# Gated cross-attention block followed by a gated RWKV-style channel-mix feed-forward

A Trainium2 kernel in raw Bass, and a series of changes to it. Each change is traced through the code, then its result is given.

The kernel walks `BLOCKS` blocks of 512 tokens and overlaps block `i`'s attention with block `i - 1`'s feed-forward and block `i + 1`'s queries and score maxima. Most fp32 operands are split into a high and a low part, and `product` sums the three products listed in `PRODUCTS` in one PSUM bank. The scalar engine makes high parts and activations; the vector engine and GpSimd make low parts, layer-norm statistics, residuals and differences; the sync engine issues the DMAs. PSUM banks such as `s_bank`, `g_bank`, `d_bank` and `o_bank` are reused by several stages. All order between engines comes from counting semaphores, whose awaited values are mostly computed from the block, tile and chunk indices.

## The inputs

The reference program's inputs, by name, type and shape:

~~~text
x: float32 [4, 2048, 512]
ctx_1024: float32 [4, 154, 512]
g_xattn: float32 [1]
g_ffn: float32 [1]
L0_xattn_Wq: float32 [512, 512]
L0_xattn_Wk: float32 [512, 512]
L0_xattn_Wv: float32 [512, 512]
L0_xattn_Wo: float32 [512, 512]
L0_ffn_W_r: float32 [512, 512]
L0_ffn_W_k: float32 [512, 512]
L0_ffn_W_v: float32 [512, 512]
L0_ffn_mu_r: float32 [512]
L0_ffn_mu_k: float32 [512]
~~~

## The kernel

This version passes the check below. Parts that the changes do not touch are left out, as marked.

~~~python
from contextlib import ExitStack
import concourse.bass as bass
from concourse import mybir
F32 = mybir.dt.float32
F32R = mybir.dt.float32r
F16 = mybir.dt.float16
ALU = mybir.AluOpType
ACT = mybir.ActivationFunctionType
AX = mybir.AxisListType
HI, LO = 0, 1
PRODUCTS = ((HI, HI), (HI, LO), (LO, HI))
def flamingo_block(nc, x, ctx_columns, g_xattn, g_ffn, Wq, Wk, Wv, Wo, W_r, W_k, W_v, mu_r, mu_k, out):
    B, T, D = x.shape
    H = 16
    DH = D // H
    P = 128
    C = D // P
    G = H // 4
    N = 512
    TT = N // P
    BLOCKS = B * T // N
    PER_BATCH = T // N
    S = 154
    TAIL = 32
    OVER = P + TAIL - S
    SCALE = float(DH) ** -0.5
    EPS = 1e-5
# ... lines 28 to 30 left out
    k_scratch = nc.dram_tensor("k_scratch", [B, P, 2, G, P], F32, kind="Internal").ap()
    kt_scratch = nc.dram_tensor("kt_scratch", [P, 2, G, B * TAIL], F32, kind="Internal").ap()
    v_scratch = nc.dram_tensor("v_scratch", [B, P, 2, D], F16, kind="Internal").ap()
    vt_scratch = nc.dram_tensor("vt_scratch", [B, TAIL, 2, D], F16, kind="Internal").ap()
    with ExitStack() as ctx:
        def sb(name, shape, dt):
            return ctx.enter_context(nc.sbuf_tensor(name, shape, dt))
        def psum(name):
            return ctx.enter_context(nc.psum_tensor(name, [P, 512], F32))
        def sem(name):
            return ctx.enter_context(nc.semaphore(name))
        def as_loaded(name):
            with nc.sbuf_tensor(f"{name}_loaded", [P, 2, C, N], F32) as whole:
                return whole[:, LO, :, :]
        def parts(name):
            return as_loaded(name), sb(name, [P, 2, C, N], F32R)
        (WqT_loaded, WqT), (WoT_loaded, WoT), (WrT_loaded, WrT), (WkT2_loaded, WkT2), (WvT2_loaded, WvT2) = (
# ... lines 48 to 51 left out
        with nc.sbuf_tensor("x2_before", [P, C * N], F32), nc.sbuf_tensor("x2", [P, C, N + 1], F32) as x2:
# ... lines 53 to 72 left out
        negsel = sb("negsel", [P, G, P], F32R)
        mask = sb("mask", [P, 1], F32)
        minus_half = sb("minus_half", [P, 1], F32)
        flag = sb("flag", [P, BLOCKS], F32)
        carry = sb("carry", [P, C], F32)
        mu = sb("mu", [P, 2, C], F32)
        gate = sb("gate", [P, 4], F32)
        gate_tanh = sb("gate_tanh", [P, 2], F32)
        stats = sb("stats", [P, 2, TT, 6], F32)
        mv = sb("mv", [P, 2, TT, 2], F32)
        ve = sb("ve", [P, 2, TT], F32)
        rstd = sb("rstd", [P, 2, TT], F32)
        nm = sb("nm", [P, 2, TT], F32)
        nb = sb("nb", [P, 2, TT], F32)
        eps = sb("eps", [P, 1], F32)
        recip = sb("recip", [P, N // 32], F32)
        k2 = (place[:, 0, :], place[:, 1, :])
        th = (place[:, 4, :], place[:, 2, :])
        kept = place[:, 3, :]
# ... lines 92 to 137 left out
        av_done = sem("av_done")
        d_turned, recip_ready, recip_spread, attn32_ready = (
            sem(n) for n in ("d_turned", "recip_ready", "recip_spread", "attn32_ready"))
        attn_hi, attn_lo = sem("attn_hi"), sem("attn_lo")
        wo_done, x1_ready = sem("wo_done"), sem("x1_ready")
        x2_done, x2_ready = sem("x2_done"), sem("x2_ready")
        x2_first, carry_ready = sem("x2_first"), sem("carry_ready")
        diff_ready = sem("diff_ready")
        xn2_last, x2_half = sem("xn2_last"), sem("x2_half")
        diff_last = [sem("diff_last01"), sem("diff_last23")]
        xk_mixed, xk_hi = sem("xk_mixed"), sem("xk_hi")
        xr_mixed, xr_hi = sem("xr_mixed"), sem("xr_hi")
        xk_lo, xr_lo = sem("xk_lo"), sem("xr_lo")
        k_done, k2_ready, k2_hi, k2_lo = (sem(n) for n in ("k_done", "k2_ready", "k2_hi", "k2_lo"))
        relu_ready = [sem("relu01_ready"), sem("relu23_ready")]
        out_last = sem("out_last")
        r_done, th_ready, v_done, u_ready, out_ready = (sem(n) for n in ("r_done", "th_ready", "v_done", "u_ready", "out_ready"))
        SCORE_UNITS = G * 5
        score_bank = [s_bank[n % 4] for _ in range(G) for n in range(5)]
        ROUNDS = [[(g, t) for t in range(3)] for g in range(3)] + [[(g, 3) for g in range(3)], [(3, t) for t in range(3)], [(3, 3)]]
        MAX_UNITS = 4 * len(ROUNDS)
        LAST = BLOCKS - 1
# ... lines 160 to 163 left out
        xr_bank = [d_bank, d_bank, o_bank, d_bank]
        K_BANK = R_BANK = V_BANK = WO_BANK = [g_bank[n] for n in (0, 1, 0, 1)]
        HALF = N // 2
        K_END = s_bank[0:2] + s_bank[3:4] + g_bank[0:1]
        R_END = [g_bank[1], d_bank, g_bank[1], d_bank]
        V_END = [s_bank[2], o_bank, s_bank[0], s_bank[1]]
        V3_END = s_bank[2]
        MIX_END = [s_bank[2], o_bank]
        X2_END = [o_bank, d_bank, d_bank, d_bank]
        Q_BANK = [g_bank[n] for n in (1, 0, 1, 0)]
        K_LOADS, V_LOADS, FIRST_TAILS = 7, 5, 5
        early = ((Wk, buf1, buf1_loaded), (Wq, WqT, WqT_loaded), (Wv, buf2, buf2_loaded))
        late = ((Wo, WoT, WoT_loaded), (W_k, WkT2, WkT2_loaded), (W_v, WvT2, WvT2_loaded), (W_r, WrT, WrT_loaded))
        weights = early + late
        gate_of = {len(early): gate[:, 2:3], len(early) + 2: gate[:, 3:4]}
        EARLY_UNITS, ALL_UNITS = C * len(early), C * len(weights)
        def units(n):
            return range(C * n, C * n + C)
        ctx_loaded_at, ctx_parts = (buf3_loaded, xnT_loaded), (buf3, xnT)
        TILES, FIRST_TILE = (2, 3), (0, 2)
        KV = [(0, "k", g) for g in range(G)] + [(0, "v", m) for m in range(2)] + [
            (1, "k", 0), (1, "k", 1), (1, "v", 0), (1, "k", 2), (1, "v", 1), (1, "k", 3), (1, "v", 2)]
        KV_UNITS, FIRST_LATER = len(KV), G + 2
        LATER_STORES = [16 * (B - 1) if kind == "k" else 16 for _, kind, _ in KV[G + 2:]]
# ... lines 188 to 190 left out
        def v_stage(m):
            return place[:, (4, 7, 6)[m], :].bitcast(F16).rearrange("p (s n) -> p s n", s=2)
# ... lines 193 to 197 left out
        def kv_product(u):
            return kv_bank[u][:, 0:P * TILES[KV[u][0]]] if KV[u][1] == "k" else kv_bank[u][:, :]
        def w_part(u, part):
            return weights[u // C][1][:, part, u % C, :]
        def w_loaded(u):
            return weights[u // C][2][:, u % C, :]
        block = ctx.enter_context(nc.Block())
        def half(h):
            return slice(HALF * h, HALF * h + HALF)
        def halves(h):
            return LAST * C + C * h
        def wait_relu(eng, i, c):
            eng.wait_ge(relu_ready[c // 2], 2 * i + c % 2 + 1)
        def later(eng, semaphore, value):
            if not isinstance(value, int) or value > 0:
                eng.wait_ge(semaphore, value)
        @block.sync
        def _(sp):
            def load_weight(u, signal):
                sp.dma_start(w_loaded(u), weights[u // C][0][P * (u % C):P * (u % C) + P, :]).then_inc(signal, 16)
# ... lines 218 to 227 left out
            def store_first_keys():
                sp.dma_start(kt_scratch, first_keys[:, :, :, 0:P].bitcast(F32)).then_inc(k_stored, 16)
                sp.dma_start(k_scratch[0], first_keys[:, :, :, P:2 * P].bitcast(F32)).then_inc(k_stored, 16)
# ... lines 231 to 237 left out
            def store_first_values():
                sp.dma_start(vt_scratch.rearrange("b r s n -> (b r) s n"), v_stage(0)).then_inc(v_stored, 16)
                sp.dma_start(v_scratch[0], v_stage(1)).then_inc(v_stored, 16)
# ... lines 241 to 250 left out
            def load_xa(i, t):
                sp.dma_start(xa[:, t, :], x_tiles[i, t]).then_inc(xa_loaded[t], 16)
            def load_x1(i, t):
                sp.dma_start(x1[:, t, :], x_tiles[i, t]).then_inc(x1_loaded[t], 16)
# ... lines 255 to 270 left out
            def store_out(i, t):
                sp.wait_ge(out_ready, i * TT + t + 1)
                sp.dma_start(out_tiles[i, t], x1[:, t, :] if t < TT - 1 else kept).then_inc(out_stored[t], 16)
# ... lines 274 to 299 left out
            def step(i, ffn, pre):
                if pre:
                    sp.wait_ge(xT_done, (i + 1) * TT)
                    sp.wait_ge(q_lo, (i + 1) * G)
                    load_xa(i + 1, 2)
                    load_xa(i + 1, 3)
                    load_xa(i + 1, 1)
                    load_xa(i + 1, 0)
                if ffn:
                    sp.wait_ge(x1_kept, 16 * i)
                    load_x1(i, TT - 1)
                    store_out(i - 1, 0)
                    store_out(i - 1, 1)
                    sp.wait_ge(out_stored[0], 16 * i)
                    sp.wait_ge(out_stored[1], 16 * i)
                    load_x1(i, 1)
                    load_x1(i, 0)
                else:
                    load_first_values()
                    store_first_values()
                    sp.wait_ge(k_stored, 32)
                    sp.wait_ge(k_loaded, 16 * (K_LOADS - FIRST_TAILS))
                    sp.wait_ge(first_tails, FIRST_TAILS)
                    for t in range(TT):
                        load_x1(i, t)
                    for n in range(7):
                        store_later(n)
                    for n in range(7):
                        sp.wait_ge(later_stored[n], LATER_STORES[n])
                if pre:
                    load_keys(i + 1)
                if ffn:
                    store_out(i - 1, 2)
                    sp.wait_ge(out_stored[2], 16 * i)
                    load_x1(i, 2)
                if pre:
                    load_values(i + 1)
                if ffn:
                    store_out(i - 1, TT - 1)
                keep_x1(i)
# ... lines 340 to 347 left out
            for t in range(TT):
                sp.wait_ge(out_stored[t], 16 * BLOCKS)
        @block.gpsimd
        def _(pool):
# ... lines 352 to 378 left out
            pool.wait_ge(ident_ready, 1)
            link(nc.gpsimd.memset(flag[:, 0:BLOCKS:PER_BATCH], 0.0))
            link(nc.gpsimd.memset(carry[:, :], 0.0))
            link(nc.gpsimd.memset(mm[:, :, :], 0.0))
            link(nc.gpsimd.memset(k_tail[:].bitcast(F32), 0.0))
            nc.gpsimd.memset(v_tail[:, :, :, :, :], 0.0).then_inc(consts_ready, 1)
            def norm(which, i, t):
                n = i * TT + t + 1
                last = which == 1 and t == TT - 1
                pool.wait_ge(mean_ready[which], 2 * n)
                nc.gpsimd.tensor_tensor(ve[:, which, t:t + 1], mv[:, which, t, 1:2], eps[:, :], ALU.add).then_inc(var_eps_ready[which], 1)
                pool.wait_ge(var_eps_ready[which], n)
                nc.gpsimd.tensor_tensor(rstd[:, which, t:t + 1], ve[:, which, t:t + 1], minus_half[:, :], ALU.pow).then_inc(rstd_ready[which], 1)
                if last:
                    return
                pool.wait_ge(rstd_ready[which], n)
                nc.gpsimd.tensor_tensor(nb[:, which, t:t + 1], nm[:, which, t:t + 1], rstd[:, which, t:t + 1], ALU.mult).then_inc(norm_ready[which], 1)
            def first_column(i):
                later(pool, r_done, i * TT)
                later(pool, carry_ready, i)
                nc.gpsimd.tensor_tensor(x2[:, :, 0], carry[:, :], flag[:, bass.ds(i, 1)].to_broadcast([P, C]), ALU.mult).then_inc(x2_first, 1)
            def difference(i, t):
                pool.wait_ge(x2_ready, i * TT + t + 1)
# ... lines 402 to 404 left out
                tokens, before = slice(1 + P * t, 1 + P * t + P), slice(P * t, P * t + P)
                nc.gpsimd.tensor_tensor(diff[:, :, before], x2[:, :, tokens], x2[:, :, before], ALU.subtract).then_inc(diff_ready, 1)
            def q_low(i, g):
                pool.wait_ge(q_copied, i * G + g + 1)
                nc.gpsimd.tensor_tensor(buf4[:, LO, g, :], q32[g], buf4[:, HI, g, :].bitcast(F32), ALU.subtract).then_inc(q_lo, 1)
            def k2_square(i, c):
                wait_relu(pool, i, c)
                nc.gpsimd.tensor_tensor(k2[c % 2], k2[c % 2], k2[c % 2], ALU.mult).then_inc(k2_ready, 1)
            def k2_low(i, c):
                pool.wait_ge(k2_hi, i * C + c + 1)
                nc.gpsimd.tensor_tensor(buf1[:, LO, c, :], k2[c % 2], buf1[:, HI, c, :].bitcast(F32), ALU.subtract).then_inc(k2_lo, 1)
            def attn_low(i, g):
                pool.wait_ge(attn_hi, i * G + g + 1)
                nc.gpsimd.tensor_tensor(buf3[:, LO, g, :], attn32, buf3[:, HI, g, :].bitcast(F32), ALU.subtract).then_inc(attn_lo, 1)
            def output(i, t):
                if t == TT - 1:
                    pool.wait_ge(x1_kept, 16 * (i + 1))
                pool.wait_ge(u_ready, i * TT + t + 2)
                rows = x1[:, t, :] if t < TT - 1 else kept
                nc.gpsimd.tensor_tensor(rows, th[t % 2], rows, ALU.add).then_inc(out_ready, 1)
            def k2_parts(i):
                for c in range(C):
# ... lines 427 to 434 left out
            def weight_low(some):
                for u in some:
                    pool.wait_ge(w_hi, u + 1)
                    nc.gpsimd.tensor_tensor(w_part(u, LO), w_loaded(u), w_part(u, HI).bitcast(F32), ALU.subtract).then_inc(w_lo_pool, 1)
# ... lines 439 to 461 left out
            def step(i, ffn, pre):
                if ffn:
                    k2_parts(i - 1)
                if pre:
                    norm(0, i + 1, 0)
                    norm(0, i + 1, 1)
                for g in range(1, G):
                    attn_low(i, g - 1)
                    if ffn:
                        output(i - 1, g - 1)
                    if pre:
                        for t in ((2, 3), (), ())[g - 1]:
                            norm(0, i + 1, t)
                attn_low(i, G - 1)
                if pre:
                    for g in range(G - 1):
                        q_low(i + 1, g)
                if not ffn:
                    pool.wait_ge(kv_done, KV_UNITS)
                    for n in range(7):
                        pool.wait_ge(later_stored[n], LATER_STORES[n])
                first_column(i)
                if not pre:
                    return
                norm(1, i, 0)
                norm(1, i, 1)
                difference(i, 0)
                norm(1, i, 2)
                difference(i, 1)
                norm(1, i, 3)
                difference(i, 2)
                pool.wait_ge(xk_mixed, (i + 1) * C)
                q_low(i + 1, 3)
                if ffn:
                    output(i - 1, TT - 1)
# ... lines 497 to 520 left out
        def _(act):
            def high(dst, src, done):
                nc.scalar.activation(dst, src, ACT.Copy).then_inc(done, 1)
# ... lines 524 to 563 left out
            def norm2(i, t, pre):
                if t >= 2:
                    act.wait_ge(x2_done, i * TT + t - 1)
                elif pre:
                    act.wait_ge(xT_done, (i + 1) * TT + t + 1)
                act.wait_ge(norm_ready[1], i * (TT - 1) + t + 1)
                nc.scalar.activation(xn2[t % 2], x1[:, t, :], ACT.Identity, bias=nb[:, 1, t:t + 1],
                                     scale=rstd[:, 1, t:t + 1]).then_inc(xn2_ready, 1)
# ... lines 572 to 586 left out
            def q_split(i, g, loop):
                q_high(i, g, loop)
                q_copy(i, g, loop)
            def k2_high(i, c):
                act.wait_ge(k2_ready, i * C + c + 1)
                high(buf1[:, HI, c, :], k2[c % 2], k2_hi)
# ... lines 593 to 611 left out
            def attn_high(i, g):
                act.wait_ge(attn32_ready, i * G + g + 1)
                high(buf3[:, HI, g, :], attn32, attn_hi)
# ... lines 615 to 623 left out
            def mix_high(i, dst, c, src, mixed_ready, hi_ready):
                act.wait_ge(mixed_ready, i * C + c + 1)
                high(dst[:, HI, c, :], src[c][:, :], hi_ready)
            def xr_high(i, c):
                mix_high(i, buf2, c, xr_bank, xr_mixed, xr_hi)
            def xk_high(i, c):
                mix_high(i, buf3, c, xk_bank, xk_mixed, xk_hi)
            def mT_copy(i):
                act.wait_ge(mT_done, i + 1)
                high(mT[:, :], mT_bank[:, :], mT_ready)
# ... lines 634 to 639 left out
            def weight_highs(some):
                for u in some:
                    weight_high(u)
# ... lines 643 to 728 left out
            def end_k_high(h, c):
                end_high(xk_end, h, c, xk_mixed, xk_hi)
            def end_r_high(h, c):
                end_high(xr_end, h, c, xr_mixed, xr_hi)
            def end_relu(h, c):
                act.wait_ge(k_done, halves(h) + c + 1)
                if h:
                    act.wait_ge(k2_lo, halves(0) + c + 1)
                nc.scalar.activation(k2_end[c], K_END[c][:, half(h)], ACT.Relu).then_inc(relu_ready[0], 1)
            def end_k2_high(h, c):
                act.wait_ge(k2_ready, halves(h) + c + 1)
                high(buf1[:, HI, c, half(h)], k2_end[c], k2_hi)
            def end_tanh(t):
                act.wait_ge(r_done, LAST * TT + t + 1)
                nc.scalar.activation(th_end[t], R_END[t][:, :], ACT.Tanh, scale=0.5).then_inc(th_ready, 1)
            def end_x2_copy(t):
                act.wait_ge(x2_done, LAST * TT + t + 1)
                later(act, r_done, LAST * TT)
                nc.scalar.activation(x2[:, :, 1 + P * t:1 + P * t + P],
                                     X2_END[t][:, :].rearrange("p (c n) -> p c n", c=C), ACT.Copy).then_inc(x2_ready, 1)
            norm2(LAST, 0, False)
            norm2(LAST, 1, False)
            end_x2_copy(0)
            end_x2_copy(1)
            end_k_high(0, 0)
            norm2(LAST, 2, False)
            for c in range(1, C):
                end_k_high(0, c)
            end_x2_copy(2)
            for c in range(3):
                end_r_high(0, c)
            end_x2_copy(3)
            end_r_high(0, 3)
            for c in range(C):
                end_relu(0, c)
            for c in range(C):
                end_k_high(1, c)
            end_tanh(0)
            for c in range(C):
                end_r_high(1, c)
                end_k2_high(0, c)
            end_tanh(1)
            for c in range(C):
                end_relu(1, c)
            for c in range(C):
                end_k2_high(1, c)
            for t in (2, 3):
                end_tanh(t)
        @block.vector
        def _(dve):
            def low(dst, src, hi, done):
                nc.vector.tensor_tensor(dst, src, hi.bitcast(F32), ALU.subtract).then_inc(done, 1)
            dve.wait_ge(heads_ready, 1)
            nc.vector.tensor_copy(negsel[:, :, :].rearrange("p g n -> p (g n)"), place[:, 6, :]).then_inc(dve_small, 1)
            def weight_low(units):
                for u in units:
                    dve.wait_ge(w_hi, u + 1)
                    if u // C in gate_of:
                        nc.vector.scalar_tensor_tensor(w_part(u, LO), w_loaded(u), gate_of[u // C], w_part(u, HI).bitcast(F32),
                                                       ALU.mult, ALU.subtract).then_inc(w_lo, 1)
                    else:
                        low(w_part(u, LO), w_loaded(u), w_part(u, HI), w_lo)
            def ctx_low():
                for m in range(TILES[0]):
                    parts, tokens = ctx_parts[0], slice(P * m, P * m + P)
                    dve.wait_ge(ctx_hi, m + 1)
                    low(parts[:, LO, :, tokens], ctx_loaded_at[0][:, :, tokens], parts[:, HI, :, tokens], ctx_lo)
            def kv_low_part(u):
                dve.wait_ge(kv_hi, u + 1)
                if KV[u] == (0, "v", 0):
                    nc.vector.scalar_tensor_tensor(kv_place(u, LO), kv_product(u), mask[:, :], kv_place(u, HI),
                                                   ALU.mult, ALU.subtract).then_inc(kv_lo, 1)
                elif KV[u][1] == "v":
                    nc.vector.tensor_tensor(kv_place(u, LO), kv_product(u), kv_place(u, HI), ALU.subtract).then_inc(kv_lo, 1)
                else:
                    low(kv_place(u, LO), kv_product(u), kv_place(u, HI), kv_lo)
            def moments(which, i, t, src):
                nc.vector.bn_stats(stats[:, which, t, :], src).then_inc(bn_ready[which], 1)
                dve.wait_ge(bn_ready[which], i * TT + t + 1)
                nc.vector.tensor_scalar(nm[:, which, t:t + 1], stats[:, which, t, 1:2], stats[:, which, t, 4:5], -0.5,
                                        ALU.add, ALU.mult).then_inc(mean_ready[which], 1)
                nc.vector.bn_aggr(mv[:, which, t, :], stats[:, which, t, :]).then_inc(mean_ready[which], 1)
            def moments1(i, t):
                dve.wait_ge(xa_loaded[t], 16 * (i + 1))
                moments(0, i, t, xa[:, t, :])
            ctx_low()
            weight_low(range(C))
            moments1(0, 0)
            moments1(0, 1)
            kv_low_part(0)
            moments1(0, 2)
            moments1(0, 3)
            kv_low_part(1)
            kv_low_part(2)
            weight_low((C, C + 1))
            kv_low_part(3)
            weight_low((C + 2, C + 3))
            dve.wait_ge(tails_ready, 1)
            nc.vector.reduce_max(mask[:, :], tail_rows[:, :], AX.X).then_inc(mask_ready, 1)
            def xT_low(i, t):
                dve.wait_ge(xT_hi, i * TT + t + 1)
                cols = slice(P * t, P * t + P)
                src = xT_bank[t][:, :].rearrange("p (c n) -> p c n", c=C)
                nc.vector.tensor_tensor(xnT[:, LO, :, cols], src, xnT[:, HI, :, cols].bitcast(F32), ALU.subtract).then_inc(xT_lo, 1)
            def reduce_max(i, r, heads=range(4)):
                (g, t), pairs = ROUNDS[r][0], len(ROUNDS[r])
                for j in heads:
                    if r == j == 0:
                        later(dve, mT_done, i)
                    dve.wait_ge(max_done, i * MAX_UNITS + 4 * r + j + 1)
                    scores = s_bank[j][:, 0:S * pairs].rearrange("p (n s) -> p n s", n=pairs)
                    column = TAIL * j + g
                    maxima = mm[:, t:t + pairs, column] if ROUNDS[r][-1][1] > t else mm[:, t, column:column + pairs]
                    nc.vector.reduce_max(maxima, scores, AX.X).then_inc(reduced, 1)
            def p_low(i, g, n):
                dve.wait_ge(p_full, i * SCORE_UNITS + 5 * g + n + 1)
                nc.vector.tensor_tensor(pq[:, n, LO, :], score_bank[5 * g + n][:, :], pq[:, n, HI, :], ALU.subtract).then_inc(p_lo, 1)
            def attend(i, g):
                n = i * G + g + 1
# ... lines 848 to 855 left out
                dve.wait_ge(recip_ready, n)
                nc.vector.transpose(attn32, recip[:, :, None].to_broadcast([P, N // 32, 32])).then_inc(recip_spread, 1)
                dve.wait_ge(recip_spread, n)
                nc.vector.tensor_tensor(attn32, o_bank[:, :], attn32, ALU.mult).then_inc(attn32_ready, 1)
            def k_relu(i, c, bank=K_BANK):
                dve.wait_ge(k_done, i * C + c + 1)
                dve.wait_ge(k2_lo, i * C + c - 1)
                nc.vector.tensor_scalar(k2[c % 2], bank[c][:, :], 0.0, None, ALU.max).then_inc(relu_ready[1], 1)
            def gated(i, t, bank):
                dve.wait_ge(th_ready, i * TT + t + 1)
                dve.wait_ge(v_done, i * TT + t + 1)
                nc.vector.scalar_tensor_tensor(th[t % 2], th[t % 2], 1.0, bank[:, :], ALU.add, ALU.mult).then_inc(u_ready, 1)
            def residual(i, t, whole=True):
                dve.wait_ge(x1_loaded[t], 16 * (i + 1))
                dve.wait_ge(wo_done, i * TT + t + 1)
                nc.vector.tensor_tensor(x1[:, t, :], WO_BANK[t][:, :], x1[:, t, :], ALU.add).then_inc(x1_ready, 1)
                if whole:
                    moments2(i, t)
            def moments2(i, t):
                dve.wait_ge(x1_ready, i * TT + t + 1)
                moments(1, i, t, x1[:, t, :])
            def norm2_last(i):
                t = TT - 1
                dve.wait_ge(rstd_ready[1], i * TT + t + 1)
                dve.wait_ge(x2_done, i * TT + t - 1)
                nc.vector.tensor_scalar(xn2[t % 2], x1[:, t, :], mv[:, 1, t, 0:1], rstd[:, 1, t:t + 1],
                                        ALU.subtract, ALU.mult).then_inc(xn2_last, 1)
            def difference_last(i, half):
                if half == 0:
                    dve.wait_ge(diff_ready, (i + 1) * (TT - 1))
                    dve.wait_ge(x2_half, i + 1)
                else:
                    dve.wait_ge(x2_ready, (i + 1) * TT)
                chunks = slice(2 * half, 2 * half + 2)
                nc.vector.tensor_tensor(diff[:, chunks, N - P:N], x2[:, chunks, N - P + 1:N + 1], x2[:, chunks, N - P:N],
                                        ALU.subtract).then_inc(diff_last[half], 1)
            def keep_carry(i):
                dve.wait_ge(x2_ready, (i + 1) * TT)
                dve.wait_ge(x2_first, i + 1)
                nc.vector.tensor_copy(carry[:, :], x2[:, :, N]).then_inc(carry_ready, 1)
            def mix_k(i, c):
                if c % 2 == 0:
                    dve.wait_ge(diff_last[c // 2], i + 1)
                if c >= 2:
                    dve.wait_ge(xk_lo, i * C + c - 1)
                nc.vector.scalar_tensor_tensor(xk_bank[c][:, :], diff[:, c, :], mu[:, 1, c:c + 1], x2[:, c, 0:N], ALU.mult, ALU.add).then_inc(xk_mixed, 1)
            def mix_r(i, c, queries=True):
                if c == 0:
                    dve.wait_ge(xk_lo, (i + 1) * C)
                elif c != 2:
                    dve.wait_ge(xr_lo, i * C + (c + 1) // 2)
                elif queries:
                    dve.wait_ge(mT_ready, i + 2)
                nc.vector.scalar_tensor_tensor(xr_bank[c][:, :], diff[:, c, :], mu[:, 0, c:c + 1], x2[:, c, 0:N], ALU.mult, ALU.add).then_inc(xr_mixed, 1)
            def mix_low(i, dst, c, src, hi_ready, lo_ready):
                dve.wait_ge(hi_ready, i * C + c + 1)
                low(dst[:, LO, c, :], src[c][:, :], dst[:, HI, c, :], lo_ready)
            def xr_low(i, c):
                mix_low(i, buf2, c, xr_bank, xr_hi, xr_lo)
            def xk_low(i, c):
                mix_low(i, buf3, c, xk_bank, xk_hi, xk_lo)
# ... lines 917 to 928 left out
            def step(i, ffn, pre):
# ... lines 930 to 992 left out
                reduce_max(i + 1, 1)
                if not ffn:
                    weight_low(units(5)[2:])
                reduce_max(i + 1, 2)
                residual(i, 0)
                reduce_max(i + 1, 3, (0, 1))
                residual(i, 1)
                reduce_max(i + 1, 3, (2, 3))
                residual(i, 2)
                residual(i, 3)
                norm2_last(i)
                difference_last(i, 0)
                mix_k(i, 0)
                difference_last(i, 1)
                mix_k(i, 1)
                xk_low(i, 0)
                if ffn:
                    gated(i - 1, TT - 1, V_BANK[TT - 1])
                xk_low(i, 1)
# ... lines 1012 to 1025 left out
            def end_mix(h, c, m, column, mixed_ready):
# ... lines 1027 to 1032 left out
                nc.vector.scalar_tensor_tensor(MIX_END[c % 2][:, half(h)], diff[:, c, half(h)], mu[:, column, c:c + 1],
                                               x2[:, c, half(h)], ALU.mult, ALU.add).then_inc(mixed_ready, 1)
            def end_k_mix(h, c):
                end_mix(h, c, 8 * h + c, 1, xk_mixed)
            def end_r_mix(h, c):
                end_mix(h, c, 8 * h + 4 + c, 0, xr_mixed)
# ... lines 1039 to 1041 left out
            def end_k_low(h, c):
                end_low(xk_end, h, c, xk_hi, xk_lo)
            def end_r_low(h, c):
                end_low(xr_end, h, c, xr_hi, xr_lo)
            def end_gated(t):
                dve.wait_ge(th_ready, LAST * TT + t + 1)
                dve.wait_ge(v_done, LAST * TT + t + 1)
                nc.vector.scalar_tensor_tensor(th_end[t], th_end[t], 1.0, V_END[t][:, :], ALU.add, ALU.mult).then_inc(u_ready, 1)
            gated(LAST - 1, TT - 1, V3_END)
            for t in range(3):
# ... lines 1052 to 1054 left out
            end_difference(1)
            end_k_mix(0, 1)
            end_k_low(0, 0)
            residual(LAST, 3, False)
            end_k_low(0, 1)
            end_k_mix(0, 2)
            end_k_mix(0, 3)
            end_k_low(0, 2)
            end_k_low(0, 3)
            moments2(LAST, 3)
            end_r_mix(0, 0)
            end_r_mix(0, 1)
            end_r_low(0, 0)
            norm2_last(LAST)
            end_r_low(0, 1)
            end_r_mix(0, 2)
            end_r_mix(0, 3)
            end_r_low(0, 2)
            end_r_low(0, 3)
# ... lines 1074 to 1079 left out
            for t in range(TT):
                end_gated(t)
            dve.wait_ge(x1_kept, 16 * BLOCKS)
            dve.wait_ge(u_ready, BLOCKS * TT + 1)
            nc.vector.tensor_tensor(kept, th_end[TT - 1], kept, ALU.add).then_inc(out_last, 1)
        @block.tensor
        def _(pe):
            def product(dst, stationary, moving, chunks, before=None):
                for c in range(chunks):
                    if before:
                        before(c)
                    for n, (s, m) in enumerate(PRODUCTS):
                        ins = nc.tensor.matmul(dst, stationary(s, c), moving(m, c), start=(c, n) == (0, 0),
                                               stop=(c, n) == (chunks - 1, len(PRODUCTS) - 1))
                return ins
            def transposed(dst, tiles):
                for n, tile in enumerate(tiles):
                    ins = nc.tensor.transpose(dst[:, P * n:P * n + P], tile, ident[:, :])
                return ins
            def cols(n):
                return slice(P * n, P * n + P)
            def rows(j):
                return slice(DH * j, DH * j + DH)
            def keys_or_values(u, before=None):
                item, kind, n = KV[u]
                if u == 0:
                    pe.wait_ge(ctx_lo, TILES[0])
                elif u == 3:
                    pe.wait_ge(kv_lo, 1)
                elif u == G:
                    pe.wait_ge(w_lo_pool, C)
                elif u == FIRST_LATER:
                    pe.wait_ge(ctx_lo_pool, TILES[1])
                    pe.wait_ge(q_copied, G)
                elif u > FIRST_LATER + 1:
                    pe.wait_ge(kv_lo, u - 1)
                if kind == "k":
                    product(kv_product(u), lambda s, c: buf1[:, s, c, cols(n)], lambda m, c: ctx_parts[item][:, m, c, 0:P * TILES[item]], C,
                            (lambda c: pe.wait_ge(w_lo, c + 1)) if u == 0 else None).then_inc(kv_done, 1)
                else:
                    product(kv_product(u), lambda s, c: ctx_parts[item][:, s, c, cols(n)], lambda m, c: buf2[:, m, c, :], C,
                            before).then_inc(kv_done, 1)
            for u in range(G):
                keys_or_values(u)
            def xT(i, t, loop):
                pe.wait_ge(xn1_ready, i * TT + t + 1)
                if loop and t == 0:
                    pe.wait_ge(attn32_ready, i * G - 1)
                elif loop:
                    pe.wait_ge(p_lo, i * SCORE_UNITS - 4 + t)
                transposed(xT_bank[t], [xa[:, t, cols(c)] for c in range(C)]).then_inc(xT_done, 1)
            def maxima(i, r):
                if r == 0:
                    pe.wait_ge(k_loaded, 16 * K_LOADS * (i + 1) - 16 * FIRST_TAILS)
                    if isinstance(i, int) and i == 0:
                        pe.wait_ge(first_tails, FIRST_TAILS)
                    later(pe, p_lo, i * SCORE_UNITS)
                    pe.wait_ge(xT_lo, (i + 1) * TT)
                else:
                    pe.wait_ge(reduced, i * MAX_UNITS + 4 * r)
                pe.wait_ge(q_hi, i * G + ROUNDS[r][-1][0] + 1)
                for n, (g, t) in enumerate(ROUNDS[r]):
                    for j in range(4):
                        ins = nc.tensor.matmul(s_bank[j][:, S * n:S * n + S], buf4[rows(j), HI, g, cols(t)], k_all[rows(j), g, :],
                                               start=True, stop=True)
                        if n == len(ROUNDS[r]) - 1:
                            ins.then_inc(max_done, 1)
            def query(i, g, loop, before=None):
                if not loop:
                    later(pe, q_copied, g - 1)
                product(Q_BANK[g][:, :], lambda s, c: WqT[:, s, c, cols(g)], lambda m, c: xnT[:, m, c, :], C,
                        before).then_inc(q_done, 1)
            def maxima_transposed(i):
                pe.wait_ge(reduced, (i + 1) * MAX_UNITS)
                later(pe, x2_ready, i * TT - 1)
                transposed(mT_bank, [mm[:, t, :] for t in range(TT)]).then_inc(mT_done, 1)
            def head_scores(i, g):
# ... lines 1157 to 1165 left out
                for j in range(4):
                    nc.tensor.matmul(s_bank[j][:, :], negsel[rows(j), g, DH * j:DH * j + 1].to_broadcast([DH, P]), mT[rows(j), :],
                                     start=False, stop=True).then_inc(scores_done, 1)
            def tail_scores(i, g):
                pe.wait_ge(p_lo, i * SCORE_UNITS + 5 * g + 1)
                for k, (s, q) in enumerate(PRODUCTS):
                    nc.tensor.matmul(s_bank[0][:, :], k_tail[:, s, g, :, :].rearrange("p j s -> p (j s)"), buf4[:, q, g, :],
                                     start=k == 0, stop=False)
                nc.tensor.matmul(s_bank[0][:, :], negsel[:, g, :], mT[:, :], start=False, stop=True).then_inc(scores_done, 1)
            def values(i, g, pre):
                pe.wait_ge(p_lo, i * SCORE_UNITS + 5 * g + 5)
                later(pe, attn32_ready, i * G + g)
# ... lines 1178 to 1195 left out
            def project(i, t, pre, before=None):
                def whole(c):
                    if before:
                        before(c)
                    if t == 0:
                        pe.wait_ge(attn_lo, i * G + c + 1)
                if t >= 2:
                    pe.wait_ge(x1_ready, i * TT + t - 1)
                elif pre:
                    pe.wait_ge(q_copied, (i + 1) * G + t + 2)
                elif t == 0:
                    pe.wait_ge(u_ready, i * TT)
                else:
                    pe.wait_ge(th_ready, i * TT)
                product(WO_BANK[t][:, :], lambda s, c: buf3[:, s, c, cols(t)], lambda m, c: WoT[:, m, c, :], C, whole).then_inc(wo_done, 1)
            def x2_transposed(i, t):
                if t < TT - 1:
                    pe.wait_ge(xn2_ready, i * (TT - 1) + t + 1)
                else:
                    pe.wait_ge(xn2_last, i + 1)
                if t < 2:
                    pe.wait_ge(attn32_ready, (i + 1) * G)
                else:
                    pe.wait_ge(x2_ready, i * TT + t - 1)
                transposed(x2_bank[t], [xn2[t % 2][:, cols(c)] for c in range(C)]).then_inc(x2_done, 1)
            def ffn_k(i, columns, before=None):
                if columns == (0, 1):
                    pe.wait_ge(q_copied, (i + 1) * G + 4)
                else:
                    wait_relu(pe, i, columns[0] - 2)
                for e in range(C):
                    if before:
                        before(e)
                    pe.wait_ge(xk_lo, i * C + e + 1)
                    for c in columns:
                        if e == 0 and c == 1:
                            pe.wait_ge(u_ready, i * TT + 1)
                        for n, (s, m) in enumerate(PRODUCTS):
                            ins = nc.tensor.matmul(K_BANK[c][:, :], WkT2[:, s, e, cols(c)], buf3[:, m, e, :],
                                                   start=(e, n) == (0, 0), stop=(e, n) == (C - 1, len(PRODUCTS) - 1))
                        if e == C - 1:
                            ins.then_inc(k_done, 1)
            def ffn_r(i, t):
# ... lines 1239 to 1242 left out
                product(R_BANK[t][:, :], lambda s, c: buf2[:, s, c, cols(t)], lambda m, c: WrT[:, m, c, :], C,
                        (lambda c: pe.wait_ge(xr_lo, i * C + c + 1)) if t == 0 else None).then_inc(r_done, 1)
            def ffn_v(i, t, beside=None):
                if t == TT - 1:
                    pe.wait_ge(x1_ready, (i + 2) * TT)
                else:
                    pe.wait_ge(th_ready, i * TT + t + 1)
                v_product(i, t, V_BANK[t], beside)
            def v_product(i, t, bank, before=None):
                if t == 0:
                    pe.wait_ge(k2_lo, (i + 1) * C)
                product(bank[:, :], lambda s, c: buf1[:, s, c, cols(t)], lambda m, c: WvT2[:, m, c, :], C, before).then_inc(v_done, 1)
            def at(chunk, what):
                return lambda c: what() if c == chunk else None
            for t in range(TT):
# ... lines 1258 to 1264 left out
                    pe.wait_ge(xT_lo, TT)
                for c in range(C):
                    ins = nc.tensor.matmul(Q_BANK[0][:, :], WqT[:, s, c, cols(0)], xnT[:, m, c, :], start=(n, c) == (0, 0),
                                           stop=(n, c) == (len(PRODUCTS) - 1, C - 1))
            ins.then_inc(q_done, 1)
            query(0, 1, False, at(1, lambda: maxima(0, 0)))
            query(0, 2, False, at(1, lambda: maxima(0, 1)))
            query(0, 3, False, at(1, lambda: maxima(0, 2)))
            maxima(0, 3)
            keys_or_values(G, at(3, lambda: maxima(0, 4)))
            def step(i, ffn, pre):
                if ffn:
                    ffn_k(i - 1, (0, 1))
                    maxima(i, 5)
                    ffn_k(i - 1, (2,), before=at(2, lambda: maxima_transposed(i)))
                else:
                    keys_or_values(G + 1, at(3, lambda: maxima(i, 5)))
                    maxima_transposed(i)
                head_scores(i, 0)
# ... lines 1284 to 1415 left out
NAMES = ("x", "ctx_1024", "g_xattn", "g_ffn", "L0_xattn_Wq", "L0_xattn_Wk", "L0_xattn_Wv", "L0_xattn_Wo",
         "L0_ffn_W_r", "L0_ffn_W_k", "L0_ffn_W_v", "L0_ffn_mu_r", "L0_ffn_mu_k")
def kernel(**inputs):
# ... lines 1419 to 1423 left out
    for name in NAMES:
# ... lines 1425 to 1431 left out
        args.append(nc.dram_tensor(f"in_{name}", a.shape, mybir.dt.from_np(a.dtype), kind="ExternalInput").ap())
    out = nc.dram_tensor("out_0", arrays["in_x"].shape, F32, kind="ExternalOutput").ap()
# ... lines 1434 to 1436 left out
~~~

## The check

Each version is built for the chip and then run in the instruction-level simulator with its race detector on. The run must end, and the outputs must be finite and agree with the reference within bounds. A version can fail by a data race (a PSUM bank conflict among them), a semaphore race, a deadlock, NaN or inf, wrong values, a read of memory that it has not written, or a refusal by the build. The simulator fills memory that was never written with NaN and refuses most reads of bytes that still belong to an earlier tile.

## Change 1, to the kernel above

~~~diff
--- before.py
+++ after.py
@@ -79,6 +79,7 @@
         gate = sb("gate", [P, 4], F32)
         gate_tanh = sb("gate_tanh", [P, 2], F32)
         stats = sb("stats", [P, 2, TT, 6], F32)
+        stats_last = sb("stats_last", [P, 2, 6], F32)
         mv = sb("mv", [P, 2, TT, 2], F32)
         ve = sb("ve", [P, 2, TT], F32)
         rstd = sb("rstd", [P, 2, TT], F32)
@@ -144,6 +145,8 @@
         x2_first, carry_ready = sem("x2_first"), sem("carry_ready")
         diff_ready = sem("diff_ready")
         xn2_last, x2_half = sem("xn2_last"), sem("x2_half")
+        wo_half, x1_half, bn_half, mean_last, aggregated = (
+            sem(n) for n in ("wo_half", "x1_half", "bn_half", "mean_last", "aggregated"))
         diff_last = [sem("diff_last01"), sem("diff_last23")]
         xk_mixed, xk_hi = sem("xk_mixed"), sem("xk_hi")
         xr_mixed, xr_hi = sem("xr_mixed"), sem("xr_hi")
@@ -170,6 +173,7 @@
         V3_END = s_bank[2]
         MIX_END = [s_bank[2], o_bank]
         X2_END = [o_bank, d_bank, d_bank, d_bank]
+        WO_LAST = [s_bank[0], g_bank[1]]
         Q_BANK = [g_bank[n] for n in (1, 0, 1, 0)]
         K_LOADS, V_LOADS, FIRST_TAILS = 7, 5, 5
         early = ((Wk, buf1, buf1_loaded), (Wq, WqT, WqT_loaded), (Wv, buf2, buf2_loaded))
@@ -385,8 +389,9 @@
             def norm(which, i, t):
                 n = i * TT + t + 1
                 last = which == 1 and t == TT - 1
-                pool.wait_ge(mean_ready[which], 2 * n)
-                nc.gpsimd.tensor_tensor(ve[:, which, t:t + 1], mv[:, which, t, 1:2], eps[:, :], ALU.add).then_inc(var_eps_ready[which], 1)
+                if not last:
+                    pool.wait_ge(mean_ready[which], 2 * n)
+                    nc.gpsimd.tensor_tensor(ve[:, which, t:t + 1], mv[:, which, t, 1:2], eps[:, :], ALU.add).then_inc(var_eps_ready[which], 1)
                 pool.wait_ge(var_eps_ready[which], n)
                 nc.gpsimd.tensor_tensor(rstd[:, which, t:t + 1], ve[:, which, t:t + 1], minus_half[:, :], ALU.pow).then_inc(rstd_ready[which], 1)
                 if last:
@@ -874,6 +879,29 @@
             def moments2(i, t):
                 dve.wait_ge(x1_ready, i * TT + t + 1)
                 moments(1, i, t, x1[:, t, :])
+            def aggregate_last(i, values, first, second):
+                nc.vector.tensor_scalar(nm[:, 1, TT - 1:TT], first, second, -0.5, ALU.add, ALU.mult).then_inc(mean_last, 1)
+                nc.vector.bn_aggr(mv[:, 1, TT - 1, :], values).then_inc(aggregated, 1)
+                dve.wait_ge(aggregated, i + 1)
+                nc.vector.tensor_scalar(ve[:, 1, TT - 1:TT], mv[:, 1, TT - 1, 1:2], EPS, None, ALU.add).then_inc(var_eps_ready[1], 1)
+            def residual_last(i):
+                t = TT - 1
+                dve.wait_ge(x1_loaded[t], 16 * (i + 1))
+                for h in range(2):
+                    if h == 0:
+                        dve.wait_ge(wo_half, i + 1)
+                    else:
+                        dve.wait_ge(wo_done, i * TT + t + 1)
+                    nc.vector.tensor_tensor(x1[:, t, half(h)], WO_LAST[h][:, half(h)], x1[:, t, half(h)],
+                                            ALU.add).then_inc((x1_half, x1_ready)[h], 1)
+                    if h == 0:
+                        dve.wait_ge(x1_half, i + 1)
+                    else:
+                        dve.wait_ge(x1_ready, i * TT + t + 1)
+                    nc.vector.bn_stats(stats_last[:, h, :], x1[:, t, half(h)]).then_inc((bn_half, bn_ready[1])[h], 1)
+                dve.wait_ge(bn_half, i + 1)
+                dve.wait_ge(bn_ready[1], i * TT + t + 1)
+                aggregate_last(i, stats_last[:, :, :], stats_last[:, 0, 1:2], stats_last[:, 1, 1:2])
             def norm2_last(i):
                 t = TT - 1
                 dve.wait_ge(rstd_ready[1], i * TT + t + 1)
@@ -999,7 +1027,7 @@
                 residual(i, 1)
                 reduce_max(i + 1, 3, (2, 3))
                 residual(i, 2)
-                residual(i, 3)
+                residual_last(i)
                 norm2_last(i)
                 difference_last(i, 0)
                 mix_k(i, 0)
@@ -1061,7 +1089,10 @@
             end_k_mix(0, 3)
             end_k_low(0, 2)
             end_k_low(0, 3)
-            moments2(LAST, 3)
+            dve.wait_ge(x1_ready, BLOCKS * TT)
+            nc.vector.bn_stats(stats[:, 1, TT - 1, :], x1[:, TT - 1, :]).then_inc(bn_ready[1], 1)
+            dve.wait_ge(bn_ready[1], BLOCKS * TT)
+            aggregate_last(LAST, stats[:, 1, TT - 1, :], stats[:, 1, TT - 1, 1:2], stats[:, 1, TT - 1, 4:5])
             end_r_mix(0, 0)
             end_r_mix(0, 1)
             end_r_low(0, 0)
@@ -1128,7 +1159,7 @@
                 elif loop:
                     pe.wait_ge(p_lo, i * SCORE_UNITS - 4 + t)
                 transposed(xT_bank[t], [xa[:, t, cols(c)] for c in range(C)]).then_inc(xT_done, 1)
-            def maxima(i, r):
+            def maxima(i, r, first=False):
                 if r == 0:
                     pe.wait_ge(k_loaded, 16 * K_LOADS * (i + 1) - 16 * FIRST_TAILS)
                     if isinstance(i, int) and i == 0:
@@ -1137,6 +1168,8 @@
                     pe.wait_ge(xT_lo, (i + 1) * TT)
                 else:
                     pe.wait_ge(reduced, i * MAX_UNITS + 4 * r)
+                if not first and r == 4:
+                    pe.wait_ge(x1_half, i)
                 pe.wait_ge(q_hi, i * G + ROUNDS[r][-1][0] + 1)
                 for n, (g, t) in enumerate(ROUNDS[r]):
                     for j in range(4):
@@ -1207,7 +1240,13 @@
                     pe.wait_ge(u_ready, i * TT)
                 else:
                     pe.wait_ge(th_ready, i * TT)
-                product(WO_BANK[t][:, :], lambda s, c: buf3[:, s, c, cols(t)], lambda m, c: WoT[:, m, c, :], C, whole).then_inc(wo_done, 1)
+                if t < TT - 1 or not pre:
+                    product(WO_BANK[t][:, :], lambda s, c: buf3[:, s, c, cols(t)], lambda m, c: WoT[:, m, c, :], C, whole).then_inc(wo_done, 1)
+                else:
+                    pe.wait_ge(reduced, (i + 1) * MAX_UNITS + 13)
+                    for h in range(2):
+                        product(WO_LAST[h][:, half(h)], lambda s, c: buf3[:, s, c, cols(t)], lambda m, c: WoT[:, m, c, half(h)],
+                                C).then_inc((wo_half, wo_done)[h], 1)
             def x2_transposed(i, t):
                 if t < TT - 1:
                     pe.wait_ge(xn2_ready, i * (TT - 1) + t + 1)
@@ -1271,7 +1310,7 @@
             query(0, 2, False, at(1, lambda: maxima(0, 1)))
             query(0, 3, False, at(1, lambda: maxima(0, 2)))
             maxima(0, 3)
-            keys_or_values(G, at(3, lambda: maxima(0, 4)))
+            keys_or_values(G, at(3, lambda: maxima(0, 4, True)))
             def step(i, ffn, pre):
                 if ffn:
                     ffn_k(i - 1, (0, 1))
~~~

The change computes the last tile's output projection in two column halves in the `WO_LAST` banks, takes its statistics by halves and moves its `ve` to the vector engine, with new semaphores. Two things are to be checked: whether `s_bank[0]` is free when `project` writes it and is read before `maxima` rewrites it, and whether `mean_ready[1]` reaches the `2 * n` that `norm` awaits in every block.

`reduce_max` raises `reduced` once per head, so 13 counts into a block are three rounds of four plus head 0 of round 3. `project` waits for them before writing `s_bank[0]`. Round 4 of `maxima(i, r)` waits for `x1_half` at `i`, raised by the addition in `residual_last(i - 1)` that reads the bank. Against `maxima` the bank is safe.

`moments` gives `mean_ready[1]` 6 counts per block, since `aggregate_last` raises `mean_last`. Block 0 awaits 2, 4 and 6. In block 1 tile 2 awaits 14 against 12, while `norm2_last(1)` holds the vector engine for tile 3's `rstd`, which GpSimd makes after tile 2's: a deadlock, one block later than the next fault.

`var_eps_ready[1]` now has two producers, GpSimd's addition and `aggregate_last`. `norm(1, 0, 1)` waits for 2, meaning its own addition. `residual_last(0)` waits on `x1_loaded`, `wo_half`, `wo_done` and vector semaphores; `project(0, 3)` waits for `x1_ready` at 2 and `reduced` at 37, both from the vector engine. So the vector engine's update can supply that count, and the wait no longer proves tile 1's `ve` written: a semaphore race.

Verdict: it fails with a semaphore race.

Result: the version failed with a semaphore race.

~~~text
SemaphoreRace: DVE (I-1957) increments semaphore 166:var_eps_ready2 from 3 to 4 and is not ordered after Pool (I-538)'s wait for it >= 2, which can be met by Pool (I-536) (incremented it to 2) and also by this update: on hardware the wait may pass after either.
~~~

## Change 2, to the kernel above

~~~diff
--- before.py
+++ after.py
@@ -79,6 +79,7 @@
         gate = sb("gate", [P, 4], F32)
         gate_tanh = sb("gate_tanh", [P, 2], F32)
         stats = sb("stats", [P, 2, TT, 6], F32)
+        stats_last = sb("stats_last", [P, 2, 6], F32)
         mv = sb("mv", [P, 2, TT, 2], F32)
         ve = sb("ve", [P, 2, TT], F32)
         rstd = sb("rstd", [P, 2, TT], F32)
@@ -144,6 +145,7 @@
         x2_first, carry_ready = sem("x2_first"), sem("carry_ready")
         diff_ready = sem("diff_ready")
         xn2_last, x2_half = sem("xn2_last"), sem("x2_half")
+        wo_half, x1_half, bn_half, aggregated = (sem(n) for n in ("wo_half", "x1_half", "bn_half", "aggregated"))
         diff_last = [sem("diff_last01"), sem("diff_last23")]
         xk_mixed, xk_hi = sem("xk_mixed"), sem("xk_hi")
         xr_mixed, xr_hi = sem("xr_mixed"), sem("xr_hi")
@@ -385,8 +387,9 @@
             def norm(which, i, t):
                 n = i * TT + t + 1
                 last = which == 1 and t == TT - 1
-                pool.wait_ge(mean_ready[which], 2 * n)
-                nc.gpsimd.tensor_tensor(ve[:, which, t:t + 1], mv[:, which, t, 1:2], eps[:, :], ALU.add).then_inc(var_eps_ready[which], 1)
+                if not last:
+                    pool.wait_ge(mean_ready[which], 2 * n)
+                    nc.gpsimd.tensor_tensor(ve[:, which, t:t + 1], mv[:, which, t, 1:2], eps[:, :], ALU.add).then_inc(var_eps_ready[which], 1)
                 pool.wait_ge(var_eps_ready[which], n)
                 nc.gpsimd.tensor_tensor(rstd[:, which, t:t + 1], ve[:, which, t:t + 1], minus_half[:, :], ALU.pow).then_inc(rstd_ready[which], 1)
                 if last:
@@ -874,6 +877,28 @@
             def moments2(i, t):
                 dve.wait_ge(x1_ready, i * TT + t + 1)
                 moments(1, i, t, x1[:, t, :])
+            def aggregate_last(i, values):
+                nc.vector.bn_aggr(mv[:, 1, TT - 1, :], values).then_inc(aggregated, 1)
+                dve.wait_ge(aggregated, i + 1)
+                nc.vector.tensor_scalar(ve[:, 1, TT - 1:TT], mv[:, 1, TT - 1, 1:2], EPS, None, ALU.add).then_inc(var_eps_ready[1], 1)
+            def residual_last(i):
+                t = TT - 1
+                dve.wait_ge(x1_loaded[t], 16 * (i + 1))
+                for h in range(2):
+                    if h == 0:
+                        dve.wait_ge(wo_half, i + 1)
+                    else:
+                        dve.wait_ge(wo_done, i * TT + t + 1)
+                    nc.vector.tensor_tensor(x1[:, t, half(h)], WO_BANK[t][:, half(h)], x1[:, t, half(h)],
+                                            ALU.add).then_inc((x1_half, x1_ready)[h], 1)
+                    if h == 0:
+                        dve.wait_ge(x1_half, i + 1)
+                    else:
+                        dve.wait_ge(x1_ready, i * TT + t + 1)
+                    nc.vector.bn_stats(stats_last[:, h, :], x1[:, t, half(h)]).then_inc((bn_half, bn_ready[1])[h], 1)
+                dve.wait_ge(bn_half, i + 1)
+                dve.wait_ge(bn_ready[1], i * TT + t + 1)
+                aggregate_last(i, stats_last[:, :, :])
             def norm2_last(i):
                 t = TT - 1
                 dve.wait_ge(rstd_ready[1], i * TT + t + 1)
@@ -999,7 +1024,7 @@
                 residual(i, 1)
                 reduce_max(i + 1, 3, (2, 3))
                 residual(i, 2)
-                residual(i, 3)
+                residual_last(i)
                 norm2_last(i)
                 difference_last(i, 0)
                 mix_k(i, 0)
@@ -1061,7 +1086,10 @@
             end_k_mix(0, 3)
             end_k_low(0, 2)
             end_k_low(0, 3)
-            moments2(LAST, 3)
+            dve.wait_ge(x1_ready, BLOCKS * TT)
+            nc.vector.bn_stats(stats[:, 1, TT - 1, :], x1[:, TT - 1, :]).then_inc(bn_ready[1], 1)
+            dve.wait_ge(bn_ready[1], BLOCKS * TT)
+            aggregate_last(LAST, stats[:, 1, TT - 1, :])
             end_r_mix(0, 0)
             end_r_mix(0, 1)
             end_r_low(0, 0)
@@ -1207,7 +1235,12 @@
                     pe.wait_ge(u_ready, i * TT)
                 else:
                     pe.wait_ge(th_ready, i * TT)
-                product(WO_BANK[t][:, :], lambda s, c: buf3[:, s, c, cols(t)], lambda m, c: WoT[:, m, c, :], C, whole).then_inc(wo_done, 1)
+                if t < TT - 1 or not pre:
+                    product(WO_BANK[t][:, :], lambda s, c: buf3[:, s, c, cols(t)], lambda m, c: WoT[:, m, c, :], C, whole).then_inc(wo_done, 1)
+                else:
+                    for h in range(2):
+                        product(WO_BANK[t][:, half(h)], lambda s, c: buf3[:, s, c, cols(t)], lambda m, c: WoT[:, m, c, half(h)],
+                                C).then_inc((wo_half, wo_done)[h], 1)
             def x2_transposed(i, t):
                 if t < TT - 1:
                     pe.wait_ge(xn2_ready, i * (TT - 1) + t + 1)
~~~

The change splits the last tile's output projection into two column halves of `WO_BANK[t]`, adds `residual_last`, and moves that tile's `ve` to the vector engine through `aggregate_last`. Two things are to be checked: whether `mean_ready[1]` receives the increments that `norm` awaits in every block, and whether the tensor engine's second half and the vector engine's read of the first half never touch that bank together.

`moments` gives `mean_ready[1]` two counts for each of tiles 0 to 2, and `aggregate_last` gives none, so a block adds 6 while `norm` keeps `2 * n`. Block 0 awaits 2, 4 and 6, all met. In block 1 tile 2 awaits 14 against 12, and `norm2_last(1)` holds the vector engine for `rstd_ready[1]` at 8. That is a deadlock, but one block away.

`WO_BANK[3]` is `g_bank[1]`, 512 fp32 columns or one 2 KiB bank. In `project` the first product fills columns 0 to 255 and raises `wo_half`; the second goes on to columns 256 to 511 with no wait between. `residual_last(0)` waits for `wo_half` at 1 and reads columns 0 to 255, unordered against the second product on the same 128 partitions.

The Trainium skill's PSUM page forbids two engines in one bank and quadrant at once, even at disjoint columns; the chip raises `PSUM_COLLISION`. This read precedes `aggregate_last`, whose increment of GpSimd's `var_eps_ready[1]` is a further unordered update.

Verdict: it fails with a data race.

Result: the version failed with a data race.

~~~text
PsumBankConflict: PSUM bank conflict (core 0): DVE READ(g_bank1) and the earlier PE WRITE(g_bank1) both use PSUM bank 7, partitions 0-31, and nothing orders them: the earlier instruction is PE instruction #692 and engine DVE is only synchronized with PE instructions through #680. Two engines may not access one 2048-byte PSUM bank within the same 32-partition quadrant at the same time, reads included and whether or not their bytes overlap (here partitions 0-127 on PE and 0-127 on DVE): the bank is one single-ported RAM per partition and the hardware does not arbitrate. On trn2 the NEFF runs to completion and NRT reports TRAINIUM_NC_ERROR_TYPE_PSUM_COLLISION (NRT_EXEC_COMPLETED_WITH_ERR, code 1004), a colliding read can return corrupted data and a colliding Activation or DVE write is mostly dropped; measured for every pairing of a PE write, an Activation read or write and a DVE read or write in one block, clean across quadrants and across banks. Order the two with a semaphore wait, or put them on different banks. (neuron-cc's scheduler fences such pairs, in a pass concourse does not run; Tile serializes the accesses to each PSUM bank.)
[cut]
~~~

## Change 3, to the kernel above

This one passes the check and is taken as given; later changes start from it.

~~~diff
--- before.py
+++ after.py
@@ -79,6 +79,7 @@
         gate = sb("gate", [P, 4], F32)
         gate_tanh = sb("gate_tanh", [P, 2], F32)
         stats = sb("stats", [P, 2, TT, 6], F32)
+        stats_last = sb("stats_last", [P, 2, 6], F32)
         mv = sb("mv", [P, 2, TT, 2], F32)
         ve = sb("ve", [P, 2, TT], F32)
         rstd = sb("rstd", [P, 2, TT], F32)
@@ -144,6 +145,8 @@
         x2_first, carry_ready = sem("x2_first"), sem("carry_ready")
         diff_ready = sem("diff_ready")
         xn2_last, x2_half = sem("xn2_last"), sem("x2_half")
+        wo_half, x1_half, bn_half, mean_last, aggregated, var_last = (
+            sem(n) for n in ("wo_half", "x1_half", "bn_half", "mean_last", "aggregated", "var_last"))
         diff_last = [sem("diff_last01"), sem("diff_last23")]
         xk_mixed, xk_hi = sem("xk_mixed"), sem("xk_hi")
         xr_mixed, xr_hi = sem("xr_mixed"), sem("xr_hi")
@@ -170,6 +173,7 @@
         V3_END = s_bank[2]
         MIX_END = [s_bank[2], o_bank]
         X2_END = [o_bank, d_bank, d_bank, d_bank]
+        WO_LAST = [s_bank[0], g_bank[1]]
         Q_BANK = [g_bank[n] for n in (1, 0, 1, 0)]
         K_LOADS, V_LOADS, FIRST_TAILS = 7, 5, 5
         early = ((Wk, buf1, buf1_loaded), (Wq, WqT, WqT_loaded), (Wv, buf2, buf2_loaded))
@@ -385,9 +389,13 @@
             def norm(which, i, t):
                 n = i * TT + t + 1
                 last = which == 1 and t == TT - 1
-                pool.wait_ge(mean_ready[which], 2 * n)
-                nc.gpsimd.tensor_tensor(ve[:, which, t:t + 1], mv[:, which, t, 1:2], eps[:, :], ALU.add).then_inc(var_eps_ready[which], 1)
-                pool.wait_ge(var_eps_ready[which], n)
+                summed = n if which == 0 else i * (TT - 1) + t + 1
+                if last:
+                    pool.wait_ge(var_last, i + 1)
+                else:
+                    pool.wait_ge(mean_ready[which], 2 * summed)
+                    nc.gpsimd.tensor_tensor(ve[:, which, t:t + 1], mv[:, which, t, 1:2], eps[:, :], ALU.add).then_inc(var_eps_ready[which], 1)
+                    pool.wait_ge(var_eps_ready[which], summed)
                 nc.gpsimd.tensor_tensor(rstd[:, which, t:t + 1], ve[:, which, t:t + 1], minus_half[:, :], ALU.pow).then_inc(rstd_ready[which], 1)
                 if last:
                     return
@@ -874,6 +882,29 @@
             def moments2(i, t):
                 dve.wait_ge(x1_ready, i * TT + t + 1)
                 moments(1, i, t, x1[:, t, :])
+            def aggregate_last(i, values, first, second):
+                nc.vector.tensor_scalar(nm[:, 1, TT - 1:TT], first, second, -0.5, ALU.add, ALU.mult).then_inc(mean_last, 1)
+                nc.vector.bn_aggr(mv[:, 1, TT - 1, :], values).then_inc(aggregated, 1)
+                dve.wait_ge(aggregated, i + 1)
+                nc.vector.tensor_scalar(ve[:, 1, TT - 1:TT], mv[:, 1, TT - 1, 1:2], EPS, None, ALU.add).then_inc(var_last, 1)
+            def residual_last(i):
+                t = TT - 1
+                dve.wait_ge(x1_loaded[t], 16 * (i + 1))
+                for h in range(2):
+                    if h == 0:
+                        dve.wait_ge(wo_half, i + 1)
+                    else:
+                        dve.wait_ge(wo_done, i * TT + t + 1)
+                    nc.vector.tensor_tensor(x1[:, t, half(h)], WO_LAST[h][:, half(h)], x1[:, t, half(h)],
+                                            ALU.add).then_inc((x1_half, x1_ready)[h], 1)
+                    if h == 0:
+                        dve.wait_ge(x1_half, i + 1)
+                    else:
+                        dve.wait_ge(x1_ready, i * TT + t + 1)
+                    nc.vector.bn_stats(stats_last[:, h, :], x1[:, t, half(h)]).then_inc((bn_half, bn_ready[1])[h], 1)
+                dve.wait_ge(bn_half, i + 1)
+                dve.wait_ge(bn_ready[1], i * TT + t + 1)
+                aggregate_last(i, stats_last[:, :, :], stats_last[:, 0, 1:2], stats_last[:, 1, 1:2])
             def norm2_last(i):
                 t = TT - 1
                 dve.wait_ge(rstd_ready[1], i * TT + t + 1)
@@ -999,7 +1030,7 @@
                 residual(i, 1)
                 reduce_max(i + 1, 3, (2, 3))
                 residual(i, 2)
-                residual(i, 3)
+                residual_last(i)
                 norm2_last(i)
                 difference_last(i, 0)
                 mix_k(i, 0)
@@ -1061,7 +1092,10 @@
             end_k_mix(0, 3)
             end_k_low(0, 2)
             end_k_low(0, 3)
-            moments2(LAST, 3)
+            dve.wait_ge(x1_ready, BLOCKS * TT)
+            nc.vector.bn_stats(stats[:, 1, TT - 1, :], x1[:, TT - 1, :]).then_inc(bn_ready[1], 1)
+            dve.wait_ge(bn_ready[1], BLOCKS * TT)
+            aggregate_last(LAST, stats[:, 1, TT - 1, :], stats[:, 1, TT - 1, 1:2], stats[:, 1, TT - 1, 4:5])
             end_r_mix(0, 0)
             end_r_mix(0, 1)
             end_r_low(0, 0)
@@ -1128,7 +1162,7 @@
                 elif loop:
                     pe.wait_ge(p_lo, i * SCORE_UNITS - 4 + t)
                 transposed(xT_bank[t], [xa[:, t, cols(c)] for c in range(C)]).then_inc(xT_done, 1)
-            def maxima(i, r):
+            def maxima(i, r, first=False):
                 if r == 0:
                     pe.wait_ge(k_loaded, 16 * K_LOADS * (i + 1) - 16 * FIRST_TAILS)
                     if isinstance(i, int) and i == 0:
@@ -1207,7 +1241,13 @@
                     pe.wait_ge(u_ready, i * TT)
                 else:
                     pe.wait_ge(th_ready, i * TT)
-                product(WO_BANK[t][:, :], lambda s, c: buf3[:, s, c, cols(t)], lambda m, c: WoT[:, m, c, :], C, whole).then_inc(wo_done, 1)
+                if t < TT - 1 or not pre:
+                    product(WO_BANK[t][:, :], lambda s, c: buf3[:, s, c, cols(t)], lambda m, c: WoT[:, m, c, :], C, whole).then_inc(wo_done, 1)
+                else:
+                    pe.wait_ge(reduced, (i + 1) * MAX_UNITS + 13)
+                    for h in range(2):
+                        product(WO_LAST[h][:, half(h)], lambda s, c: buf3[:, s, c, cols(t)], lambda m, c: WoT[:, m, c, half(h)],
+                                C).then_inc((wo_half, wo_done)[h], 1)
             def x2_transposed(i, t):
                 if t < TT - 1:
                     pe.wait_ge(xn2_ready, i * (TT - 1) + t + 1)
@@ -1271,7 +1311,7 @@
             query(0, 2, False, at(1, lambda: maxima(0, 1)))
             query(0, 3, False, at(1, lambda: maxima(0, 2)))
             maxima(0, 3)
-            keys_or_values(G, at(3, lambda: maxima(0, 4)))
+            keys_or_values(G, at(3, lambda: maxima(0, 4, True)))
             def step(i, ffn, pre):
                 if ffn:
                     ffn_k(i - 1, (0, 1))
~~~

## Change 4, on top of change 3

~~~diff
--- before.py
+++ after.py
@@ -389,13 +389,13 @@
             def norm(which, i, t):
                 n = i * TT + t + 1
                 last = which == 1 and t == TT - 1
-                summed = n if which == 0 else i * (TT - 1) + t + 1
+                if not last:
+                    pool.wait_ge(mean_ready[which], 2 * n)
+                    nc.gpsimd.tensor_tensor(ve[:, which, t:t + 1], mv[:, which, t, 1:2], eps[:, :], ALU.add).then_inc(var_eps_ready[which], 1)
                 if last:
                     pool.wait_ge(var_last, i + 1)
                 else:
-                    pool.wait_ge(mean_ready[which], 2 * summed)
-                    nc.gpsimd.tensor_tensor(ve[:, which, t:t + 1], mv[:, which, t, 1:2], eps[:, :], ALU.add).then_inc(var_eps_ready[which], 1)
-                    pool.wait_ge(var_eps_ready[which], summed)
+                    pool.wait_ge(var_eps_ready[which], n if which == 0 else i * (TT - 1) + t + 1)
                 nc.gpsimd.tensor_tensor(rstd[:, which, t:t + 1], ve[:, which, t:t + 1], minus_half[:, :], ALU.pow).then_inc(rstd_ready[which], 1)
                 if last:
                     return
@@ -1171,6 +1171,8 @@
                     pe.wait_ge(xT_lo, (i + 1) * TT)
                 else:
                     pe.wait_ge(reduced, i * MAX_UNITS + 4 * r)
+                if not first and r == 4:
+                    pe.wait_ge(x1_half, i)
                 pe.wait_ge(q_hi, i * G + ROUNDS[r][-1][0] + 1)
                 for n, (g, t) in enumerate(ROUNDS[r]):
                     for j in range(4):
~~~

The change rewrites the waits in `norm`, using `2 * n` for `mean_ready` and a written-out count for `var_eps_ready`, and adds a wait on `x1_half` before round 4 of `maxima` except in the first call. Two things are to be checked: whether `mean_ready[1]` reaches `2 * n` for every tile that awaits it, and whether the `x1_half` wait keeps `maxima` from overwriting `s_bank[0]` without stalling the tensor engine.

`moments` raises `mean_ready[1]` twice for each of tiles 0 to 2, and `aggregate_last` raises `mean_last` for tile 3, so a block adds 6. `norm` waits for `2 * n` with `n = i * TT + t + 1`, which counts four tiles per block. Block 0 awaits 2, 4 and 6, all met. Block 1 awaits 10, 12 and 14, while its three tiles take the count from 6 to 12, so `norm(1, 1, 2)` stops.

The next counts come from `moments2(2, 0)`, behind `norm2_last(1)` on the vector engine. That call waits for `rstd_ready[1]` at 8. Block 0 gave 4 and block 1's tiles 0 and 1 gave 2; counts 7 and 8 belong to `norm(1, 1, 2)` and `norm(1, 1, 3)`. GpSimd waits for the vector engine, which waits for GpSimd.

`maxima(i, 4)` waits for `x1_half` at `i`, raised by the addition in `residual_last(i - 1)` that reads `s_bank[0]`. In `step` that call stands before `norm2_last`, so the bank is ordered without needing its block's last `rstd`. The circle over `mean_ready[1]` still stops the kernel.

Verdict: it deadlocks.

Result: the version deadlocked.

~~~text
DeadlockException: Deadlock detected!
simulate(): machine quiescent with 7 timeline(s) still parked — deadlock:
  Core 0: PL waits for DVE, DVE waits for PL.
  The program has branches, so an instruction said to be still to come may never run.
  Core 0: PL is stuck at I-707 (TensorTensor, kernel.py:394): mean_ready2 (Sem164) is 12 and must be >= 14. DVE I-2306 (TensorScalarPtr, kernel.py:816) adds 1 on each pass of its loop, and DVE is stuck in that loop at I-2356; 11 more instructions would add to it.
  Core 0: DVE is stuck at I-2356 (EventSemaphore, just before kernel.py:912): rstd_ready2 (Sem168) is 6 and must be >= 8. PL I-687 (TensorTensor, kernel.py:399) adds 1 on each pass of its loop, and PL is stuck in that loop at I-707; 7 more instructions would add to it.
[cut]
~~~
